# A change to a kernel

A Trainium2 kernel in raw Bass. Each change is traced through the code before it is run; then its result is given, and at the end why.

## The kernel

This version passes the check below. Parts that the changes do not touch are left out, as marked.

~~~python
from contextlib import ExitStack
import concourse.bass as bass
from concourse import mybir
F32 = mybir.dt.float32
F32R = mybir.dt.float32r
F16 = mybir.dt.float16
BF16 = mybir.dt.bfloat16
I32 = mybir.dt.int32
ALU = mybir.AluOpType
ACT = mybir.ActivationFunctionType
AX = mybir.AxisListType.X
P = 128
B, S, D = 64, 128, 256
N = B * S
HD, W = 16, 16
DC = D // P
GB = 4
GT = GB * S
NGROUP = B // GB
# ... lines 20 to 26 left out
E, TOPK, F = 8, 2, 1024
# ... lines 28 to 41 left out
WS = 64.0
WA = 16.0
NEG = -1.0e30
C_ID, C_BAND, C_VM, C_TRI, C_ONE = 0, 128, 128 + 512, 128 + 512 + 4, 128 + 512 + 4 + 128
# ... lines 46 to 48 left out
C_E8 = C_TOK + TOPK * B
# ... lines 50 to 54 left out
C_COLR = C_COL + TOPK * B
C_END = C_COLR + TOPK * B
def cnt(k, r, per=1):
    return k * (8 * per) + (r + 1) * per
def gcnt(k, r, per=1):
    return k * (2 * per) + (r // 4 + 1) * per
def build_kernel(nc, x, ctxT, gx, gf, wqT, bq, wkT, bk, wvT, bv, bvP, woP, bo, wgT, w1, w2, consts, out):
    ctx = ExitStack()
    with ctx:
        def sb(name, shape, dt=F32):
            return ctx.enter_context(nc.sbuf_tensor(name, shape, dt))
        def sem(name):
            return ctx.enter_context(nc.semaphore(name))
        xn_rows = nc.dram_tensor("xn_rows", [N + TRASH, DX], F32, kind="Internal").ap()
        w_split = nc.dram_tensor("w_split", [E, P, 2, CE], F16, kind="Internal").ap()
        cst = sb("cst", [P, C_END])
        ident = cst[:, C_ID:C_ID + P]
# ... lines 72 to 76 left out
        logits = sb("logits", [P, B, E])
        att = ctx.enter_context(ExitStack())
        def sa(name, shape, dt=F32):
            return att.enter_context(nc.sbuf_tensor(name, shape, dt))
# ... lines 81 to 86 left out
        ps_m = pa("ps_m", [P, 512])
        w_raw = sa("w_raw", [P, 3, DC, D])
        w_hl = sa("w_hl", [P, 3, 2, DC, D], F16)
        wo_sb = sa("wo_sb", [P, 2, D])
        wg_sb = sa("wg_sb", [P, DC, E])
# ... lines 92 to 97 left out
        gx_s = sa("gx_s", [P, 1])
        xg = sa("xg", [P, 2, GB, D])
        cg = sa("cg", [P, 2, DC, GT])
        c_hl = sa("c_hl", [P, 2, DC, GT], F16)
        xn = sa("xn", [P, GB, D])
        xT_hl = sa("xT_hl", [P, 2, DC, GT], F16)
        stat = sa("stat", [P, GB, 6])
        mv = sa("mv", [P, GB, 2])
        rstd = sa("rstd", [P, GB])
        full = sa("full", [P, DC, GT])
        xb = sa("xb", [P, 2, GB, D])
        q_hl = sa("q_hl", [P, 2, DC, GT], F16)
        qd = sa("qd", [P, 2, 2, DC, GT // QB, V4, QB], F16)
        kT = sa("kT", [P, 2, 2, DC, GB, KS], F16)
        vw = sa("vw", [P, 2, 2, 2, GB, D], F16)
        mx = sa("mx", [P, 16])
        es = sa("es", [P, 2, 16, SLOT])
        esum = sa("esum", [P, 16])
        rinv = sa("rinv", [P, 2, 4, 2])
        pT = sa("pT", [P, 2, 8, P], F16)
        osb = sa("osb", [P, 16, HD])
        oT = sa("oT", [P, 2, 4, QB])
        x1 = sa("x1", [P, 2, D])
        stat2 = sa("stat2", [P, 6])
# ... lines 122 to 128 stand in the diff
        eps_t = sa("eps_t", [P, GB])
        zrow = sa("zrow", [P, DX])
        mr, shift = sa("mr", [P, GB]), sa("shift", [P, GB])
        mr2, shift2 = sa("mr2", [P, 1]), sa("shift2", [P, 1])
        wp_raw = sa("wp_raw", [P, WR, PIECE])
        wp_s = sa("wp_s", [P, 2, 2, PIECE], F16)
        const_in, weights_in, bias_in = sem("const_in"), sem("weights_in"), sem("bias_in")
        wo_in = sem("wo_in")
        init_dve, init_pool, init_act = sem("init_dve"), sem("init_pool"), sem("init_act")
        x_in = [sem(f"x_in{i}") for i in range(2)]
        c_in = [sem(f"c_in{i}") for i in range(2)]
        dve_ln = sem("dve_ln")
        xn_done, xT_ps, xT_hi, xT_lo = sem("xn_done"), sem("xT_ps"), sem("xT_hi"), sem("xT_lo")
        c_hi, c_lo, xb_done = sem("c_hi"), sem("c_lo"), sem("xb_done")
        q_ps, q_hi, q_lo, qd_zero, qd_first = sem("q_ps"), sem("q_hi"), sem("q_lo"), sem("qd_zero"), sem("qd_first")
        qd_in = [sem(f"qd_in{i}") for i in range(2)]
        pads, bias_ps, bias_sum = sem("pads"), sem("bias_ps"), sem("bias_sum")
        k_ps, k_hi, k_lo = sem("k_ps"), sem("k_hi"), sem("k_lo")
        v_ps, v_hi, v_lo = sem("v_ps"), sem("v_hi"), sem("v_lo")
        v_shift = [sem(f"v_shift{i}") for i in range(2)]
        s_ps, mx_done, s_sub, e_done = sem("s_ps"), sem("mx_done"), sem("s_sub"), sem("e_done")
        sum_done = sem("sum_done")
# ... lines 151 to 157 stand in the diff
        full_done = sem("full_done")
        var_done, var2_done = sem("var_done"), sem("var2_done")
        rstd_done, rstd2_done = sem("rstd_done"), sem("rstd2_done")
        mr_done, mr2_done = sem("mr_done"), sem("mr2_done")
        shift_done, shift2_done = sem("shift_done"), sem("shift2_done")
        wp_in = [sem(f"wp_in{i}") for i in range(WR)]
        wp_out = [sem(f"wp_out{i}") for i in range(2)]
        wp_step, wp_done, wp_hi = sem("wp_step"), sem("wp_done"), sem("wp_hi")
        x_g = x.rearrange("(g b s) d -> g s b d", b=GB, s=S)
        c_g = ctxT.rearrange("(c p) (g t) -> g p c t", p=P, t=GT)
        def isint(k):
# ... lines 169 to 175 stand in the diff
        def first(g):
            return -1 if g == 1 else 2 if g == 2 else 4 * g - 7
        def at(r, lag):
            return [4 * g for g in range(1, NGROUP) if first(g) + lag == r]
        def fcnt(r, part):
            return 2 * (r // 4) + (0 if part == 0 else 1)
        def before_scores(r, lag):
            return [r + lag] if r % 4 == (-lag) % 4 and 4 <= r + lag < B else []
        w1_flat = w1.rearrange("e p c f -> e p (c f)")
        w2_flat = w2.rearrange("e p c d -> e p (c d)")
        def piece_of(k, r):
            e, m = k + r // NPIECE, r % NPIECE
            half = DC * F // PIECE
            src = w1_flat if m < half else w2_flat
            if isint(e):
                return src[e, :, (m % half) * PIECE:(m % half + 1) * PIECE], w_split[e, :, :, m * PIECE:(m + 1) * PIECE]
            return (src[bass.ds(e, 1), :, (m % half) * PIECE:(m % half + 1) * PIECE].rearrange("a p n -> p (a n)"),
                    w_split[bass.ds(e, 1), :, :, m * PIECE:(m + 1) * PIECE].rearrange("a p h n -> p (a h) n"))
        block = att.enter_context(nc.Block())
        @block.sync
        def _(sp):
            sp.dma_start(xg[:, 0], x_g[0]).then_inc(x_in[0], 16)
            sp.dma_start(cst[:, :], consts).then_inc(const_in, 16)
            for n, w in enumerate((wqT, wkT, wvT)):
# ... lines 200 to 208 left out
            sp.dma_start(wo_sb[:, :, :], woP).then_inc(wo_in, 16)
            sp.dma_start(wg_sb[:, :, :], wgT.rearrange("(c p) e -> p c e", p=P)).then_inc(wo_in, 16)
# ... lines 211 to 231 left out
                        rows = slice(64 * half + 16 * v, 64 * half + 16 * v + 16)
                        sp.dma_start(qd[rows, g, :, :, :, v].rearrange("p a c n s -> p (a c n) s"),
                                     q_hl[rows, :, :, :].rearrange("p a c (n s) -> p (a c n) s", s=QB)).then_inc(qd_in[g], 16)
            def load_x(k, r):
                g, nxt = (r // 4) % 2, r // 4 + 2
                if nxt < NGROUP:
                    sp.wait_ge(xn_done, gcnt(k, r))
                    sp.wait_ge(xb_done, gcnt(k, r))
                    sp.dma_start(xg[:, g], x_g[nxt]).then_inc(x_in[g], 16)
            def load_c(k, r):
                g, nxt = (r // 4) % 2, r // 4 + 2
                if nxt < NGROUP:
                    sp.wait_ge(c_hi, gcnt(k, r))
                    sp.wait_ge(c_lo, gcnt(k, r))
                    sp.dma_start(cg[:, g], c_g[nxt]).then_inc(c_in[g], 16)
            load_c(0, 0)
            sp.wait_ge(qd_zero, 1)
            sp.wait_ge(init_dve, 3)
            shift_v(0, 0)
            load_x(0, 0)
            def step(k, r):
                if valid(k, r, 2):
                    sp.wait_ge(wp_done, cnt(k, r - 2))
                    sp.dma_start(piece_of(k, r - 2)[1], wp_s[:, r % 2]).then_inc(wp_out[r % 2], 16)
# ... lines 256 to 261 stand in the diff
                    sp.wait_ge(x1_done, cnt(k, r - 2))
                    sp.dma_start(out[bass.ds(row, S), :], x1[:, b]).then_inc(x1_out[b], 16)
                    sp.wait_ge(xn2_done, cnt(k, r - 2))
                    sp.dma_start(xn_rows[bass.ds(row, S), 0:D], xn2[:, b]).then_inc(xn2_out[b], 16)
                for base in at(r, 2):
                    heads_of_q(k, base)
                for base in at(r, 4):
                    shift_v(k, base)
                for base in before_scores(r, 3):
                    load_x(k, base)
# ... lines 272 to 277 stand in the diff
                sp.wait_ge(xn2_out[b], 16 * (B // 2))
            for n in range(WR):
                sp.wait_ge(wp_in[n], 16 * ((B + WR - 1 - n) // WR))
            sp.wait_ge(zero_out, 32)
            for g in range(2):
                sp.wait_ge(x_in[g], 16 * (NGROUP // 2))
                sp.wait_ge(c_in[g], 16 * (NGROUP // 2))
                sp.wait_ge(qd_in[g], 128 * (NGROUP // 2 - 1 + g))
        @block.gpsimd
        def _(pool):
            pool.memset(zrow[:, :], 0.0).then_inc(init_pool, 1)
            pool.memset(mhalf[:, :], -0.5)
            pool.memset(eps_t[:, :], EPS)
            pool.memset(es[:, :, :, :], 0.0).then_inc(init_pool, 1)
            pool.wait_ge(init_pool, 2)
            def split_c(k, r):
                g = (r // 4) % 2
                pool.wait_ge(c_hi, gcnt(k, r))
                pool.tensor_tensor(c_hl[:, 1], cg[:, g], c_hl[:, 0], ALU.subtract).then_inc(c_lo, 1)
            def add_xb(k, r):
                g = (r // 4) % 2
                pool.wait_ge(x_in[g], 16 * (k + r // 8 + 1))
                pool.tensor_tensor(xb[:, g], xg[:, g], gbo[:, :].unsqueeze(1).to_broadcast([P, GB, D]), ALU.add).then_inc(xb_done, 1)
            def low_part(k, r, part):
                g = (r // 4) % 2
                pool.wait_ge(full_done, fcnt(r, part))
                if part == 0:
                    pool.tensor_tensor(xT_hl[:, 1], full[:, :, :], xT_hl[:, 0], ALU.subtract).then_inc(xT_lo, 1)
                if part == 3:
                    pool.tensor_tensor(vw[:, g, 1, 1], full[:, :, :].rearrange("p a (b d) -> p (a b) d", d=D), vw[:, g, 1, 0],
                                       ALU.subtract).then_inc(v_lo, 1)
            def rstd_in(k, r):
                pool.wait_ge(dve_ln, gcnt(k, r, 2))
                pool.tensor_tensor(var_e[:, :], mv[:, :, 1], eps_t[:, :], ALU.add).then_inc(var_done, 1)
                pool.wait_ge(var_done, gcnt(k, r))
                if not isint(k) or r >= 4:
                    pool.wait_ge(xn_done, gcnt(k, r - 4))
                pool.tensor_tensor(rstd[:, :], var_e[:, :], mhalf[:, 0:GB], ALU.pow).then_inc(rstd_done, 1)
                pool.wait_ge(rstd_done, gcnt(k, r))
                pool.tensor_tensor(mr[:, :], mv[:, :, 0], rstd[:, :], ALU.mult).then_inc(mr_done, 1)
                pool.wait_ge(mr_done, gcnt(k, r))
                pool.tensor_tensor(shift[:, :], zrow[:, 0:GB], mr[:, :], ALU.subtract).then_inc(shift_done, 1)
            def low_piece(k, r):
                b = r % 2
                pool.wait_ge(wp_hi, cnt(k, r))
                if not isint(k) or r >= 2:
                    pool.wait_ge(wp_out[b], 16 * (4 * k + r // 2))
                pool.tensor_tensor(wp_s[:, b, 1], wp_raw[:, r % WR], wp_s[:, b, 0], ALU.subtract).then_inc(wp_done, 1)
            rstd_in(0, 0)
            split_c(0, 0)
            rstd_in(0, 4)
            pool.wait_ge(init_act, 2)
            pool.tensor_scalar(gx_s[:, :], gtanh[:, 0:1], 1.0 / WA, None, ALU.mult)
            low_part(0, 0, 3)
            pool.wait_ge(bias_sum, 1)
            pool.tensor_scalar(gbo[:, :], gbo[:, :], gtanh[:, 0:1], None, ALU.mult).then_inc(init_pool, 1)
# ... lines 334 to 340 stand in the diff
                    pool.wait_ge(st2_done, cnt(k, r - 2, 2))
                    pool.tensor_tensor(var_e2[:, :], mv2[:, 1:2], eps_t[:, 0:1], ALU.add).then_inc(var2_done, 1)
                    pool.wait_ge(var2_done, cnt(k, r - 2))
                    if valid(k, r, 3):
                        pool.wait_ge(xn2_done, cnt(k, r - 3))
                    pool.tensor_tensor(rstd2[:, :], var_e2[:, :], mhalf[:, 0:1], ALU.pow).then_inc(rstd2_done, 1)
                    pool.wait_ge(rstd2_done, cnt(k, r - 2))
                    pool.tensor_tensor(mr2[:, :], mv2[:, 0:1], rstd2[:, :], ALU.mult).then_inc(mr2_done, 1)
                    pool.wait_ge(mr2_done, cnt(k, r - 2))
                    pool.tensor_tensor(shift2[:, :], zrow[:, 0:1], mr2[:, :], ALU.subtract).then_inc(shift2_done, 1)
                for base in at(r, 3):
                    low_part(k, base, 3)
                for base in at(r, 0):
                    low_part(k, base, 0)
                for base in at(r, 1):
                    split_c(k, base)
                if valid(k, r, 1):
                    low_piece(k, r - 1)
                for base in before_scores(r, 4):
                    if r >= 1:
                        pool.wait_ge(x1_done, cnt(k, r - 1))
                    add_xb(k, base)
            schedule(pool, step)
        @block.scalar
        def _(act):
            def ctx_hi(k, r):
                g = (r // 4) % 2
                act.wait_ge(c_in[g], 16 * (k + r // 8 + 1))
                if not isint(k) or r >= 4:
                    act.wait_ge(v_ps, gcnt(k, r - 4))
                act.activation(c_hl[:, 0], cg[:, g], ACT.Copy).then_inc(c_hi, 1)
            def keep_full(k, r, part):
                if part > 0:
                    act.wait_ge(xT_lo, gcnt(k, r))
                elif not isint(k) or r >= 4:
                    act.wait_ge(v_lo, gcnt(k, r - 4))
                act.activation(full[:, :, :], ps_g[:, :, :], ACT.Copy).then_inc(full_done, 1)
            def prep(k, r, part):
                g = (r // 4) % 2
                if part == 0:
                    act.wait_ge(xT_ps, gcnt(k, r))
                    act.activation(xT_hl[:, 0], ps_g[:, :, :], ACT.Copy).then_inc(xT_hi, 1)
# ... lines 383 to 395 left out
                if part == 2:
                    act.wait_ge(k_ps, gcnt(k, r))
                    src = ps_g if r >= 4 else ps_p
                    act.activation(kT[:, g, 0, :, :, KPAD:KS], src[:, :, :].rearrange("p c (b s) -> p c b s", b=GB), ACT.Copy).then_inc(k_hi, 1)
                if part == 3:
                    act.wait_ge(v_ps, gcnt(k, r))
                    act.activation(vw[:, g, 1, 0], ps_g[:, :, :].rearrange("p a (b d) -> p (a b) d", d=D), ACT.Copy).then_inc(v_hi, 1)
                    keep_full(k, r, 3)
            def norm_out(k, r, batches):
                g = (r // 4) % 2
                act.wait_ge(shift_done, gcnt(k, r))
                if not isint(k) or r >= 4:
                    act.wait_ge(xT_ps, gcnt(k, r - 4))
                for b in batches:
                    i = act.activation(xn[:, b], xg[:, g, b], ACT.Identity, bias=shift[:, b:b + 1], scale=rstd[:, b:b + 1])
                if GB - 1 in batches:
                    i.then_inc(xn_done, 1)
            def weights(k, r):
                act.wait_ge(s_sub, cnt(k, r))
                win = es[:, r % 2, :, SLOT - KW:SLOT]
                act.activation(win, win, ACT.Exp, scale=HD ** -0.5 / (WA * WA)).then_inc(e_done, 1)
            def norm2(k, r):
                b = r % 2
# ... lines 419 to 426 stand in the diff
                act.activation(wp_raw[:, n], wp_raw[:, n], ACT.Copy, scale=WS).then_inc(wp_step, 1)
                if not isint(k) or r >= 2:
                    act.wait_ge(wp_out[b], 16 * (4 * k + r // 2))
                act.wait_ge(wp_step, cnt(k, r))
                act.activation(wp_s[:, b, 0], wp_raw[:, n], ACT.Copy).then_inc(wp_hi, 1)
            norm_out(0, 0, range(GB))
            act.wait_ge(weights_in, 16 * 3)
            act.activation(w_hl[:, :, 0], w_raw[:, :], ACT.Copy, scale=WA).then_inc(init_act, 1)
            ctx_hi(0, 0)
            prep(0, 0, 0)
            act.wait_ge(bias_in, 16 * 7)
            act.activation(bv_rep[:, :, :], bv_p[:, :].unsqueeze(2).to_broadcast([P, 2, P]), ACT.Copy)
            act.activation(gtanh[:, :], gates[:, :], ACT.Tanh).then_inc(init_act, 1)
            prep(0, 0, 1)
            prep(0, 0, 2)
# ... lines 442 to 447 stand in the diff
                if valid(k, r, 0):
                    for h in range(2):
                        act.wait_ge(pT_ps, cnt(k, r, 2) - 1 + h)
                        act.activation(pT[:, 0, 4 * h:4 * h + 4], ps_p[:, h].rearrange("p (b n) -> p b n", n=P), ACT.Copy).then_inc(pT_hi, 1)
                if valid(k, r, 1):
                    act.wait_ge(oT_ps, cnt(k, r - 1))
                    for half in range(2):
# ... lines 455 to 463 stand in the diff
                    for base in at(r, 0):
                        prep(k, base, 0)
                if valid(k, r, -2):
                    weights(k, r + 2)
                for base in at(r, 1):
                    ctx_hi(k, base)
                for part in (3, 2, 1):
                    for base in at(r, part):
                        prep(k, base, part)
                if at(r, 3):
                    for base in at(r, 0):
                        prep(k, base, 0)
                if valid(k, r, 2):
                    norm2(k, r - 2)
                for base in at(r, -1):
                    norm_out(k, base, range(GB))
            schedule(act, step)
        @block.tensor
        def _(pe):
            def prep(k, r, part):
                g = (r // 4) % 2
                if part == 0:
                    pe.wait_ge(xn_done, gcnt(k, r))
# ... lines 487 to 489 left out
                    for c in range(DC):
                        for b in range(GB):
                            i = pe.transpose(ps_g[:, c, b * P:(b + 1) * P], xn[:, b, c * P:(c + 1) * P], ident)
# ... lines 493 to 535 left out
            pe.wait_ge(wo_in, 32)
            pe.wait_ge(init_act, 2)
            for v in range(2):
                i = pe.matmul(ps_m[:, 0:D], bv_rep[:, v], wo_sb[:, v], start=(v == 0), stop=(v == 1))
            i.then_inc(bias_ps, 1)
            def mask_scores(k, r):
                if not isint(k) or r >= 1:
# ... lines 543 to 569 left out
            def turn_p(k, r):
                pe.wait_ge(e_done, cnt(k, r))
                if not isint(k) or r >= 1:
                    pe.wait_ge(o_done, cnt(k, r - 1))
                for n in range(8):
                    i = pe.transpose(ps_p[:, n // 4, (n % 4) * P:(n % 4 + 1) * P],
                                     es[:, r % 2, 2 * n:2 * n + 2].rearrange("p a s -> p (a s)"), ident)
                    if n % 4 == 3:
                        i.then_inc(pT_ps, 1)
            def turn_o(k, r):
                o = osb[:, :, :].rearrange("p (j a c h) d -> p j a (c h d)", j=2, h=2, a=2)
                for qb in range(4):
                    i = pe.transpose(ps_o[0:64, qb * P:(qb + 1) * P], o[:, qb // 2, qb % 2], ident)
                i.then_inc(oT_ps, 1)
            def heads_out(k, r):
                g, b = (r // 4) % 2, r % 4
                if b == 0:
                    pe.wait_ge(v_hi, gcnt(k, r))
                    pe.wait_ge(v_lo, gcnt(k, r))
                pe.wait_ge(pT_hi, cnt(k, r, 2))
                pe.wait_ge(pT_lo, cnt(k, r, 2))
                for par in (1, 0):
                    if par == 0 and b == 0:
                        pe.wait_ge(v_shift[g], 32 * (k + r // 8 + 1))
                    for half in range(2):
                        for c in range(DC):
                            n = half * 4 + par * 2 + c
                            d0 = c * P + half * 64
                            m = par * 4 + c * 2 + half
                            for a, w in ((0, 0), (0, 1), (1, 0)):
                                for j in range(2):
                                    rows = slice(64 * j, 64 * j + 64)
                                    i = pe.matmul(ps_p[:, j, m * 64:(m + 1) * 64], pT[rows, a, n], vw[rows, g, par, w, b, d0:d0 + 64],
                                                  start=(a == 0 and w == 0), stop=(a == 1))
# ... lines 604 to 630 stand in the diff
                    pe.wait_ge(o_done, cnt(k, r - 1))
                    if valid(k, r, 2):
                        pe.wait_ge(oT_done, cnt(k, r - 2))
                if valid(k, r, 0):
# ... lines 635 to 647 stand in the diff
                for base, part in parts[:1]:
                    prep(k, base, part)
                if valid(k, r, 0):
# ... lines 651 to 658 stand in the diff
                    mask_scores(k, r + 3)
            pe.wait_ge(init_dve, 3)
            mask_scores(0, 0)
            scores(0, 0)
            mask_scores(0, 1)
            scores(0, 1)
            prep(0, 4, 0)
            mask_scores(0, 2)
            schedule(pe, step)
        @block.vector
        def _(dve):
            def norm_in(k, r, batches):
                g = (r // 4) % 2
                dve.wait_ge(x_in[g], 16 * (k + r // 8 + 1))
                for b in batches:
                    i = dve.bn_stats(stat[:, b], xg[:, g, b])
                if GB - 1 in batches:
                    i.then_inc(dve_ln, 1)
            def aggregate_in(k, r):
                for b in range(GB):
                    i = dve.bn_aggr(mv[:, b], stat[:, b])
                i.then_inc(dve_ln, 1)
            def low_q(k, r):
                dve.wait_ge(q_hi, gcnt(k, r))
                for c in range(DC):
                    i = dve.scalar_tensor_tensor(out=q_hl[:, 1, c], in0=ps_g[:, c], scalar=bq_s[:, c:c + 1], in1=q_hl[:, 0, c],
                                                 op0=ALU.add, op1=ALU.subtract)
                i.then_inc(q_lo, 1)
            def low_x(k, r):
                dve.wait_ge(xT_hi, gcnt(k, r))
                dve.tensor_tensor(xT_hl[:, 1], ps_g[:, :, :], xT_hl[:, 0], ALU.subtract).then_inc(xT_lo, 1)
            def masks_of_q(g):
                dve.wait_ge(q_lo, 1)
                for v in range(V4):
                    i = dve.tensor_scalar(qd[:, g, :, :, :, v].rearrange("p a c n s -> p (a c n) s"), q_hl[:, :, :, :].rearrange("p a c (n s) -> p (a c n) s", s=QB),
                                          vmask[:, v:v + 1], None, ALU.mult)
# ... lines 695 to 700 left out
            dve.tensor_copy(identb[:, :], ident)
            dve.tensor_copy(bandb[:, :], cst[:, C_BAND:C_BAND + 512]).then_inc(init_dve, 1)
            dve.wait_ge(init_act, 1)
            dve.scalar_tensor_tensor(out=w_hl[:, :, 1], in0=w_raw[:, :], scalar=WA, in1=w_hl[:, :, 0], op0=ALU.mult, op1=ALU.subtract).then_inc(init_dve, 1)
            low_x(0, 0)
            dve.wait_ge(bias_in, 16 * 7)
            dve.tensor_scalar(bq_s[:, :], bqk[:, 0], WA, None, ALU.mult).then_inc(pads, 1)
            dve.tensor_scalar(bk_n[:, :], bqk[:, 1], -WA, None, ALU.mult)
            dve.tensor_scalar(bv_n[:, :], bv_n[:, :], -WA, None, ALU.mult).then_inc(pads, 1)
# ... lines 710 to 722 left out
            for g in range(2):
                for c in range(DC):
                    dve.tensor_tensor(k_pad(g, c, 1), bk_b[c], k_pad(g, c, 0), ALU.subtract)
                i = dve.tensor_tensor(v_pad(g, 1), bv_b, v_pad(g, 0), ALU.subtract)
            i.then_inc(init_dve, 1)
            def low_k(k, r):
# ... lines 729 to 731 left out
                dve.tensor_tensor(kT[:, g, 1, :, :, KPAD:KS], src[:, :, :].rearrange("p c (b s) -> p c b s", b=GB),
                                  kT[:, g, 0, :, :, KPAD:KS], ALU.subtract).then_inc(k_lo, 1)
# ... lines 734 to 741 left out
            def add_bias():
                dve.wait_ge(bias_ps, 1)
                dve.tensor_tensor(gbo[:, :], ps_m[:, 0:D], gbo[:, :], ALU.add).then_inc(bias_sum, 1)
            def soft(k, r):
# ... lines 746 to 749 left out
                if r >= 2 or not isint(k):
# ... lines 751 to 753 left out
                dve.tensor_tensor(es[:, r % 2, :, SLOT - KW:SLOT], sc, mx[:, :].unsqueeze(2).to_broadcast([P, 16, KW]),
                                  ALU.subtract).then_inc(s_sub, 1)
            def low_p(k, r):
                for h in range(2):
                    dve.wait_ge(pT_hi, cnt(k, r, 2) - 1 + h)
                    dve.tensor_tensor(pT[:, 1, 4 * h:4 * h + 4], ps_p[:, h].rearrange("p (b n) -> p b n", n=P), pT[:, 0, 4 * h:4 * h + 4],
                                      ALU.subtract).then_inc(pT_lo, 1)
            def sum_weights(k, r):
                dve.wait_ge(e_done, cnt(k, r))
                dve.tensor_reduce(esum[:, :], es[:, r % 2, :, SLOT - KW:SLOT], AX, ALU.add).then_inc(sum_done, 1)
            def invert_sums(k, r):
                dve.wait_ge(sum_done, cnt(k, r))
                if not isint(k) or r >= 1:
                    dve.wait_ge(o_done, cnt(k, r - 1))
                dve.reciprocal(rinv[:, :, :, :].rearrange("p j x h -> p h x j"), esum[:, :].rearrange("p (h x j) -> p h x j", h=2, j=2)).then_inc(rinv_done, 1)
            def take_o(k, r):
                dve.wait_ge(rinv_done, cnt(k, r))
                dve.wait_ge(o_ps, cnt(k, r))
                if not isint(k) or r >= 1:
                    dve.wait_ge(oT_ps, cnt(k, r - 1))
                o = ps_p[:, :, :].rearrange("p a (n d) -> p (a n) d", d=64)
                for v in range(V4):
                    rows = slice(32 * v, 32 * v + 32)
                    i = dve.tensor_tensor(osb[rows], o[rows, :, v * HD:(v + 1) * HD],
                                          rinv[rows].rearrange("p j x h -> p (j x h)").unsqueeze(2).to_broadcast([32, 16, HD]), ALU.mult)
                i.then_inc(o_done, 1)
            def residual(k, r):
                b, g = r % 2, (r // 4) % 2
# ... lines 782 to 789 stand in the diff
                    dve.wait_ge(xn2_done, cnt(k, r - 2))
                dve.scalar_tensor_tensor(out=x1[:, b], in0=ps_m[:, 0:D], scalar=gx_s[:, 0:1], in1=xb[:, g, r % 4],
                                         op0=ALU.mult, op1=ALU.add).then_inc(x1_done, 1)
            def stats2(k, r):
                b = r % 2
                dve.wait_ge(x1_done, cnt(k, r))
                dve.bn_stats(stat2[:, :], x1[:, b]).then_inc(st2_done, 1)
            def aggregate2(k, r):
# ... lines 798 to 804 stand in the diff
                    if valid(k, r, 3):
                        dve.wait_ge(shift2_done, cnt(k, r - 3))
                if valid(k, r, 0):
                    sum_weights(k, r)
                if valid(k, r, 2):
                    aggregate2(k, r - 2)
                if valid(k, r, 0):
                    low_p(k, r)
                    invert_sums(k, r)
                if valid(k, r, -2):
                    soft(k, r + 2)
                if valid(k, r, 0):
# ... lines 817 to 824 stand in the diff
                    norm_in(k, base, (0, 1))
                for base in at(r, -2):
                    if base > 8:
                        norm_in(k, base, (2, 3))
                for base in at(r, 1):
                    low_q(k, base)
                for base in at(r, 2):
                    low_k(k, base)
                for base in at(r, -2):
                    if base == 8:
                        norm_in(k, base, range(GB))
                    dve.wait_ge(dve_ln, gcnt(k, base, 2) - 1)
                    dve.wait_ge(shift_done, gcnt(k, base - 4))
# ... lines 838 to 843 stand in the diff
        att.close()
        route_and_experts(nc, ctx, cst, gtanh, logits, xn_rows, w_split, out)
def route_and_experts(nc, ctx, cst, gtanh, logits, xn_rows, w_split, out):
    def sb(name, shape, dt=F32):
        return ctx.enter_context(nc.sbuf_tensor(name, shape, dt))
    def sem(name):
        return ctx.enter_context(nc.semaphore(name))
    ident = cst[:, C_ID:C_ID + P]
    KT = TOPK * B
    idx_all = sb("idx_all", [P, ST + SPARE], I32)
    pick = sb("pick", [P, ST + SPARE, TOPK])
    etab = sb("etab", [P, NT], I32)
    w_sb = sb("we_sb", [P, E, 2, CE], F16)
    w_in = sem("w_in")
    def load_expert(sp, e):
        sp.dma_start(w_sb[:, e], w_split[e]).then_inc(w_in, 16)
    with ExitStack() as rt:
        def sr(name, shape, dt=F32):
            return rt.enter_context(nc.sbuf_tensor(name, shape, dt))
        oh = sr("oh", [P, TOPK, B, E], BF16)
        trib, oneb = sr("trib", [P, P], BF16), sr("oneb", [P, P], BF16)
        lg2 = sr("lg2", [P, B, E])
        tmp = sr("tmp", [P, B, E])
        top = sr("top", [P, TOPK, B])
        eid = sr("eid", [P, TOPK, B])
        io8 = sr("io8", [P, E])
        dlt, ex, den, inv = sr("dlt", [P, B]), sr("ex", [P, B]), sr("den", [P, B]), sr("inv", [P, B])
        prob = sr("prob", [P, B, DX - D])
# ... lines 872 to 877 left out
        ntile, before, base, last = sr("ntile", [P, E]), sr("before", [P, E, E]), sr("base", [P, E]), sr("last", [P, E])
# ... lines 879 to 885 left out
        i128, ist = sr("i128", [P, P], F16), sr("ist", [P, ST], F16)
        late, spot = sr("late", [P, ST]), sr("spot", [P, ST])
        NB = 8
        at_row = sr("at_row", [P, NB, P], F16)
        at_col = sr("at_col", [P, NB, 2, ST], F16)
# ... lines 891 to 901 left out
        def bc(ap):
            return ap.unsqueeze(2).to_broadcast([P, B, E])
# ... lines 904 to 917 left out
        def _(act):
            act.activation(trib[:, :], cst[:, C_TRI:C_TRI + P], ACT.Copy)
            act.activation(oneb[:, :], cst[:, C_ONE:C_ONE + P], ACT.Copy).then_inc(wide_done, 1)
            act.activation(i128[:, :], cst[:, C_I128:C_I128 + P], ACT.Copy)
            act.activation(ist[:, :], cst[:, C_I160:C_I160 + ST], ACT.Copy).then_inc(wide_done, 1)
            act.wait_ge(dlt_done, 1)
            act.activation(ex[:, :], dlt[:, :], ACT.Exp).then_inc(exp_done, 1)
            def token_col(t, j):
                act.activation(at_col[:, j, 1], at_col[:, j, 0], ACT.Copy, scale=toks[:, bass.ds(t, 1)]).then_inc(tok_done, 1)
# ... lines 927 to 934 left out
        def _(dve):
# ... lines 936 to 940 left out
            iota = cst[:, C_E8:C_E8 + E].unsqueeze(1).to_broadcast([P, B, E])
            then(dve.tensor_scalar(io8[:, :], cst[:, C_E8:C_E8 + E], float(E), None, ALU.add))
            src = logits[:, :, :]
            for k in range(TOPK):
                then(dve.tensor_reduce(top[:, k], src, AX, ALU.max))
                then(dve.tensor_tensor(tmp[:, :, :], src, bc(top[:, k]), ALU.is_equal))
                then(dve.scalar_tensor_tensor(out=tmp[:, :, :], in0=tmp[:, :, :], scalar=-float(E),
                                              in1=io8[:, :].unsqueeze(1).to_broadcast([P, B, E]), op0=ALU.mult, op1=ALU.add))
# ... lines 949 to 951 left out
                if k == 0:
                    then(dve.scalar_tensor_tensor(out=lg2[:, :, :], in0=oh[:, 0], scalar=-3.0e38, in1=src, op0=ALU.mult, op1=ALU.add))
                    src = lg2[:, :, :]
            dve.tensor_tensor(dlt[:, :], top[:, 1], top[:, 0], ALU.subtract).then_inc(dlt_done, 1)
# ... lines 956 to 962 left out
            then(dve.tensor_tensor(before[:, :, :], ntile[:, :].unsqueeze(1).to_broadcast([P, E, E]),
                                   cst[:, C_LT8:C_LT8 + E * E].rearrange("p (a b) -> p a b", b=E), ALU.mult))
# ... lines 965 to 971 left out
            dve.tensor_scalar(prob[:, :, 0], inv[:, :], gtanh[:, 1:2], 1.0 / WS, ALU.mult, ALU.mult).then_inc(prob_done, 1)
            dve.wait_ge(prob_done, 1)
            dve.tensor_tensor(prob[:, :, 1], prob[:, :, 0], ex[:, :], ALU.mult).then_inc(prob_done, 1)
            dve.wait_ge(sums_ps, 1)
            then(dve.tensor_tensor(own[:, :, :].rearrange("p t e -> p (t e)"), ps_pre[:, :, :].rearrange("p a b -> p (a b)"),
                                   oh[:, :, :, :].rearrange("p k t e -> p (k t e)"), ALU.mult))
            then(dve.tensor_reduce(rank[:, :], own[:, :, :], AX, ALU.add))
            dve.tensor_scalar(valid_t[:, :], rank[:, :], float(CAP), None, ALU.is_lt)
            then(dve.tensor_tensor(own_base[:, :, :], oh_t, base[:, :].unsqueeze(1).to_broadcast([P, KT, E]), ALU.mult))
            then(dve.tensor_reduce(tbase[:, :], own_base[:, :, :], AX, ALU.add))
            then(dve.scalar_tensor_tensor(out=slot_f[:, :], in0=tbase[:, :], scalar=float(MT), in1=rank[:, :], op0=ALU.mult, op1=ALU.add))
# ... lines 983 to 989 left out
            then(dve.scalar_tensor_tensor(out=hi_f[:, :], in0=hi_f[:, :], scalar=1.0, in1=valid_t[:, :], op0=ALU.add, op1=ALU.mult))
            dve.tensor_tensor(tokv[:, :], cst[:, C_TOK:C_TOK + KT], tr_f[:, :], ALU.subtract)
            then(dve.tensor_scalar(hi_f[:, :], hi_f[:, :], -1.0, None, ALU.add))
            then(dve.tensor_tensor(toks[:, :], tokv[:, :], col_r[:, :], ALU.mult))
            dve.wait_ge(wide_done, 2)
            def hot(t, j):
                dve.tensor_scalar(at_row[:, j], i128[:, :], lo_f[:, bass.ds(t, 1)], None, ALU.is_equal)
                dve.tensor_scalar(at_col[:, j, 0], ist[:, :], hi_f[:, bass.ds(t, 1)], col_v[:, bass.ds(t, 1)], ALU.is_equal, ALU.mult).then_inc(hot_done, 1)
# ... lines 998 to 1010 left out
            dve.tensor_scalar(late[:, :], ps_tab[:, 0:ST], -float(B), None, ALU.is_lt)
            then(dve.scalar_tensor_tensor(out=spot[:, :], in0=ps_tab[:, 0:ST], scalar=float(S), in1=cst[:, C_PB:C_PB + ST], op0=ALU.mult, op1=ALU.add))
            dve.tensor_copy(pick[:, 0:ST, 0], late[:, :])
            then(dve.scalar_tensor_tensor(out=spot[:, :], in0=late[:, :], scalar=float(N), in1=spot[:, :], op0=ALU.mult, op1=ALU.add))
            dve.tensor_scalar(pick[:, 0:ST, 1], late[:, :], -1.0, 1.0, ALU.mult, ALU.add)
            dve.tensor_tensor(idx_all[:, 0:ST], spot[:, :], ps_tab[:, ST:2 * ST], ALU.add)
        @block.tensor
        def _(pe):
# ... lines 1019 to 1027 left out
            for k in range(TOPK):
                for e in range(E):
                    i = pe.matmul(ps_pre[:, k].rearrange("p (t e) -> p t e", e=E)[:, :, e], tot_rows[:, e],
                                  trib[:, k * B:(k + 1) * B], start=False, stop=(e == E - 1))
# ... lines 1032 to 1051 left out
    x_hl = sb("xe_hl", [P, 2, SUB, 2, D], F16)
    xT = sb("xe_T", [P, 2, 2, DC, MT], F16)
    r_sb = sb("r_sb", [P, 2, 2 * MT])
    sq_sb = sb("sq_sb", [P, 2, 2 * MT])
    h_hl = sb("h_hl", [P, HR, 2, 2 * MT], F16)
# ... lines 1057 to 1088 left out
    def _(pool):
        def gather(t, b, q):
# ... lines 1091 to 1096 left out
            for s in range(SUB):
                pool.indirect_dma_start(rows_in[:, b, s], None, xn_rows,
                                        bass.IndirectOffsetOnAxis(ap=idx_st[:, q, s:s + 1], axis=0)).then_inc(g_in[b], 16)
        def scatter(t, b, q):
            if given(t, 1):
                pool.wait_ge(y_out, 16 * SUB * t)
            for s in range(SUB):
                pool.wait_ge(ye_sb, SUB * t + s + 1)
                pool.sem_inc(pool_turn, 1)
                pool.indirect_dma_start(out, bass.IndirectOffsetOnAxis(ap=idx_st[:, q, s:s + 1], axis=0),
# ... lines 1107 to 1120 left out
    def _(act):
        def x_hi(t, b):
# ... lines 1123 to 1125 left out
            act.activation(x_hl[:, b, :, 0], rows_in[:, b, :, 0:D], ACT.Copy).then_inc(xe_hi, 1)
        def evac(t, b, q):
# ... lines 1128 to 1130 left out
            for s in range(SUB):
# ... lines 1132 to 1135 left out
                act.activation(y_sb[:, b, s], ps_y[:, b, s, 0:D], ACT.Copy, scale=p_st[:, q, s:s + 1]).then_inc(ye_sb, 1)
        def step(t, b, q):
            for c in range(NCH):
# ... lines 1139 to 1144 left out
                act.activation(r_sb[:, c % 2], ps_h[:, c % 2], ACT.Relu, scale=1.0 / WS).then_inc(relu_done, 1)
# ... lines 1146 to 1155 left out
    def _(pe):
        def weights(v, hl, at, n):
            return w_sb[:, bass.ds(v, 1), hl, at:at + n].rearrange("p a n -> p (a n)")
# ... lines 1159 to 1186 left out
        def expert_of(t):
            return pe.value_load(etab[0:1, t:t + 1] if isinstance(t, int) else etab[0:1, bass.ds(t, 1)], min_val=0, max_val=E - 1)
# ... lines 1189 to 1203 left out
    def _(dve):
        def stage(t, q):
            dve.tensor_copy(idx_st[:, q], idx_all[:, bass.ds(t * SUB, SUB)]).then_inc(staged, 1)
        def scale_rows(t, b, q):
            dve.tensor_tensor(p_two[:, :, :], rows_in[:, b, :, D:D + 2], pick[:, bass.ds(t * SUB, SUB)], ALU.mult).then_inc(p_mul, 1)
            dve.wait_ge(p_mul, t + 1)
            dve.tensor_reduce(p_st[:, q], p_two[:, :, :], AX, ALU.add).then_inc(p_done, 1)
        def x_lo(t, b):
# ... lines 1212 to 1214 left out
            dve.tensor_tensor(x_hl[:, b, :, 1], rows_in[:, b, :, 0:D], x_hl[:, b, :, 0], ALU.subtract).then_inc(xe_lo, 1)
        def step(t, b, q):
            for c in range(NCH):
                n = NCH * t + c
                dve.wait_ge(relu_done, n + 1)
                dve.tensor_tensor(sq_sb[:, c % 2], r_sb[:, c % 2], r_sb[:, c % 2], ALU.mult).then_inc(sq_done, 1)
                dve.wait_ge(sq_done, n + 1)
                dve.wait_ge(h_hi, n + 1)
                dve.tensor_tensor(h_hl[:, c % HR, 1], sq_sb[:, c % 2], h_hl[:, c % HR, 0], ALU.subtract).then_inc(h_lo, 1)
# ... lines 1224 to 1236 left out
def pack_constants():
# ... lines 1238 to 1255 left out
    c[:, C_TOK:C_TOK + TOPK * B] = p[:, None]
# ... lines 1257 to 1261 left out
    c[:, C_COL:C_COL + TOPK * B] = np.arange(TOPK * B)[None] - TOPK * B
    c[:, C_COLR:C_COLR + TOPK * B] = 1.0 / c[:, C_COL:C_COL + TOPK * B]
    return c
def kernel(x, ctx_1024, g_xattn, g_ffn, L0_xattn_Wq, L0_xattn_bq, L0_xattn_Wk, L0_xattn_bk, L0_xattn_Wv, L0_xattn_bv,
# ... lines 1266 to 1298 left out
    return r.results[0]["out_rows"][:N].reshape(B, S, D)
~~~

## The check

Each version is built for the chip and then run in the instruction-level simulator with its race detector on. The run must end, and the outputs must be finite and agree with the reference within bounds. A version can fail by a data race, a semaphore race, a deadlock, NaN or inf, wrong values, a read of memory that it has not written, or a refusal by the build. The simulator fills memory that was never written with NaN and refuses most reads of bytes that still belong to an earlier tile.

## Change 1, to the kernel above

~~~diff
--- before.py
+++ after.py
@@ -122,7 +122,9 @@
         mv2 = sa("mv2", [P, 2])
         rstd2 = sa("rstd2", [P, 1])
         xn2 = sa("xn2", [P, 2, D])
-        x2T = sa("x2T", [P, DC, P])
+        x2_hl = sa("x2_hl", [P, 2, 2, D], F16)
+        x2T = sa("x2T", [P, 2, 2 * DC, P], F16)
+        wg_hl = sa("wg_hl", [P, 2, DC, E], F16)
         var_e = sa("var_e", [P, GB])
         var_e2 = sa("var_e2", [P, 1])
         mhalf = sa("mhalf", [P, GB])
@@ -151,7 +153,9 @@
         pT_ps, pT_hi, pT_lo, rinv_done = sem("pT_ps"), sem("pT_hi"), sem("pT_lo"), sem("rinv_done")
         o_ps, o_done, oT_ps, oT_done = sem("o_ps"), sem("o_done"), sem("oT_ps"), sem("oT_done")
         y_ps, x1_done, st2_done, xn2_done = sem("y_ps"), sem("x1_done"), sem("st2_done"), sem("xn2_done")
-        x2T_ps, x2T_done, lg_ps, lg_done = sem("x2T_ps"), sem("x2T_done"), sem("lg_ps"), sem("lg_done")
+        x2_hi, x2_lo, lg_ps, lg_done = sem("x2_hi"), sem("x2_lo"), sem("lg_ps"), sem("lg_done")
+        x2T_in = [sem(f"x2T_in{i}") for i in range(2)]
+        wg_hi, wg_lo = sem("wg_hi"), sem("wg_lo")
         x1_out = [sem(f"x1_out{i}") for i in range(2)]
         xn2_out = [sem(f"xn2_out{i}") for i in range(2)]
         zero_out = sem("zero_out")
@@ -169,7 +173,7 @@
             return isinstance(k, int)
         def valid(k, r, lag):
             return not isint(k) or (8 * k + r - lag >= 0 and 8 * k + r - lag < B)
-        LAGS = 3
+        LAGS = 4
         def schedule(eng, step):
             for r in range(B + LAGS):
                 step(0, r)
@@ -256,6 +260,13 @@
                     if valid(k, r, -1):
                         n = (r + 1) % WR
                         sp.dma_start(wp_raw[:, n], piece_of(k, r + 1)[0]).then_inc(wp_in[n], 16)
+                if valid(k, r, 3):
+                    b = (r - 3) % 2
+                    sp.wait_ge(x2_hi, cnt(k, r - 3))
+                    sp.wait_ge(x2_lo, cnt(k, r - 3))
+                    if valid(k, r, 5):
+                        sp.wait_ge(lg_ps, cnt(k, r - 5))
+                    sp.dma_start_transpose(x2T[:, b], x2_hl[:, b].rearrange("p h d -> p (h d)")).then_inc(x2T_in[b], 16)
                 if valid(k, r, 2):
                     b = r % 2
                     row = (8 * k + r - 2) * S
@@ -272,6 +283,8 @@
                 for base in at(r, 2):
                     load_c(k, base)
             schedule(sp, step)
+            for b in range(2):
+                sp.wait_ge(x2T_in[b], 16 * (B // 2))
             for b in range(2):
                 sp.wait_ge(wp_out[b], 16 * (B // 2))
                 sp.wait_ge(x1_out[b], 16 * (B // 2))
@@ -334,7 +347,15 @@
             pool.wait_ge(init_pool, 3)
             add_xb(0, 0)
             low_part(0, 4, 0)
+            def low_x2(k, r):
+                b = r % 2
+                pool.wait_ge(x2_hi, cnt(k, r))
+                if r >= 2:
+                    pool.wait_ge(x2T_in[b], 16 * (r // 2))
+                pool.tensor_tensor(x2_hl[:, b, 1], xn2[:, b], x2_hl[:, b, 0], ALU.subtract).then_inc(x2_lo, 1)
             def step(k, r):
+                if valid(k, r, 3):
+                    low_x2(k, r - 3)
                 for base in at(r, -1):
                     rstd_in(k, base)
                 if valid(k, r, 2):
@@ -419,8 +440,12 @@
                 act.wait_ge(shift2_done, cnt(k, r))
                 if not isint(k) or r >= 2:
                     act.wait_ge(xn2_out[b], 16 * (4 * k + r // 2))
-                    act.wait_ge(x2T_ps, cnt(k, r - 2))
+                    act.wait_ge(x2_lo, cnt(k, r - 2))
                 act.activation(xn2[:, b], x1[:, b], ACT.Identity, bias=shift2[:, 0:1], scale=rstd2[:, 0:1]).then_inc(xn2_done, 1)
+                act.wait_ge(xn2_done, cnt(k, r))
+                if r >= 2:
+                    act.wait_ge(x2T_in[b], 16 * (r // 2))
+                act.activation(x2_hl[:, b, 0], xn2[:, b], ACT.Copy).then_inc(x2_hi, 1)
             def high_piece(k, r):
                 b, n = r % 2, r % WR
                 act.wait_ge(wp_in[n], 16 * (r // WR + 1))
@@ -442,6 +467,8 @@
             prep(0, 0, 3)
             norm_out(0, 4, range(GB))
             weights(0, 0)
+            act.wait_ge(wo_in, 32)
+            act.activation(wg_hl[:, 0], wg_sb[:, :, :], ACT.Copy, scale=WS).then_inc(wg_hi, 1)
             prep(0, 4, 0)
             weights(0, 1)
             def step(k, r):
@@ -455,9 +482,6 @@
                         i = act.activation(oT[64 * half:64 * half + 64], ps_o[0:64, :].rearrange("p (q v s) -> p v q s", q=4, v=V4)[:, 2 * half:2 * half + 2],
                                            ACT.Copy)
                     i.then_inc(oT_done, 1)
-                if valid(k, r, 3):
-                    act.wait_ge(x2T_ps, cnt(k, r - 3))
-                    act.activation(x2T[:, :, :], ps_m[:, D:2 * D].rearrange("p (c n) -> p c n", c=DC), ACT.Copy).then_inc(x2T_done, 1)
                 if valid(k, r, 1):
                     high_piece(k, r - 1)
                 if not at(r, 3):
@@ -604,27 +628,25 @@
                 i.then_inc(o_ps, 1)
             def project_o(k, r):
                 pe.wait_ge(oT_done, cnt(k, r))
-                if not isint(k) or r >= 2:
-                    pe.wait_ge(x2T_done, cnt(k, r - 2))
                 if not isint(k) or r >= 1:
                     pe.wait_ge(x1_done, cnt(k, r - 1))
                 else:
                     pe.wait_ge(bias_sum, 1)
-                if not isint(k) or r >= 3:
-                    pe.wait_ge(lg_done, cnt(k, r - 3))
+                if r >= 4:
+                    pe.wait_ge(lg_done, cnt(k, r - 4))
                 for v in range(2):
                     i = pe.matmul(ps_m[:, 0:D], oT[:, v].rearrange("p q s -> p (q s)"), wo_sb[:, v], start=(v == 0), stop=(v == 1))
                 i.then_inc(y_ps, 1)
-            def turn_x2(k, r):
+            def route(k, r):
+                pe.wait_ge(x2T_in[r % 2], 16 * (r // 2 + 1))
+                if r >= 1:
+                    pe.wait_ge(lg_done, cnt(k, r - 1))
+                else:
+                    pe.wait_ge(wg_lo, 1)
                 for c in range(DC):
-                    i = pe.transpose(ps_m[:, D + c * P:D + (c + 1) * P], xn2[:, r % 2, c * P:(c + 1) * P], ident)
-                i.then_inc(x2T_ps, 1)
-            def route(k, r):
-                pe.wait_ge(x2T_done, cnt(k, r))
-                if not isint(k) or r >= 1:
-                    pe.wait_ge(lg_done, cnt(k, r - 1))
-                for c in range(DC):
-                    i = pe.matmul(ps_m[:, D:D + E], x2T[:, c], wg_sb[:, c], start=(c == 0), stop=(c == DC - 1))
+                    for a, w in ((0, 0), (0, 1), (1, 0)):
+                        i = pe.matmul(ps_m[:, D:D + E], x2T[:, r % 2, a * DC + c], wg_hl[:, w, c], start=(c == 0 and a == 0 and w == 0),
+                                      stop=(c == DC - 1 and a == 1))
                 i.then_inc(lg_ps, 1)
             def step(k, r):
                 if valid(k, r, 1):
@@ -635,13 +657,6 @@
                     turn_p(k, r)
                 if valid(k, r, 1):
                     turn_o(k, r - 1)
-                if valid(k, r, 3):
-                    pe.wait_ge(xn2_done, cnt(k, r - 3))
-                    if valid(k, r, 2):
-                        pe.wait_ge(x1_done, cnt(k, r - 2))
-                    if not isint(k) or r >= 4:
-                        pe.wait_ge(lg_done, cnt(k, r - 4))
-                    turn_x2(k, r - 3)
                 if valid(k, r, -2):
                     scores(k, r + 2)
                 parts = [(base, part) for part in (3, 2, 1, 0) for base in at(r, part)]
@@ -651,8 +666,8 @@
                     heads_out(k, r)
                 if valid(k, r, 1):
                     project_o(k, r - 1)
-                if valid(k, r, 3):
-                    route(k, r - 3)
+                if valid(k, r, 4):
+                    route(k, r - 4)
                 for base, part in parts[1:]:
                     prep(k, base, part)
                 if valid(k, r, -3):
@@ -782,8 +797,8 @@
                 if isint(k) and k == 0 and r == 0:
                     dve.wait_ge(init_pool, 3)
                 dve.wait_ge(y_ps, cnt(k, r))
-                if not isint(k) or r >= 2:
-                    dve.wait_ge(lg_ps, cnt(k, r - 2))
+                if r >= 3:
+                    dve.wait_ge(lg_ps, cnt(k, r - 3))
                 dve.wait_ge(xb_done, gcnt(k, r))
                 if not isint(k) or r >= 2:
                     dve.wait_ge(x1_out[b], 16 * (4 * k + r // 2))
@@ -798,7 +813,7 @@
                 dve.bn_aggr(mv2[:, :], stat2[:, :]).then_inc(st2_done, 1)
             def keep_logits(k, r):
                 dve.wait_ge(lg_ps, cnt(k, r))
-                dve.tensor_copy(logits[:, bass.ds(8 * k + r, 1)].rearrange("p a e -> p (a e)"), ps_m[:, D:D + E]).then_inc(lg_done, 1)
+                dve.tensor_scalar(logits[:, r], ps_m[:, D:D + E], 1.0 / WS, None, ALU.mult).then_inc(lg_done, 1)
             def step(k, r):
                 if valid(k, r, 2):
                     dve.wait_ge(st2_done, cnt(k, r - 2, 2) - 1)
@@ -817,8 +832,8 @@
                     take_o(k, r)
                 if valid(k, r, 1):
                     residual(k, r - 1)
-                if valid(k, r, 3):
-                    keep_logits(k, r - 3)
+                if valid(k, r, 4):
+                    keep_logits(k, r - 4)
                 if valid(k, r, 1):
                     stats2(k, r - 1)
                 for base in at(r, -3):
@@ -838,6 +853,8 @@
                     aggregate_in(k, base)
             soft(0, 0)
             add_bias()
+            dve.wait_ge(wg_hi, 1)
+            dve.scalar_tensor_tensor(out=wg_hl[:, 1], in0=wg_sb[:, :, :], scalar=WS, in1=wg_hl[:, 0], op0=ALU.mult, op1=ALU.subtract).then_inc(wg_lo, 1)
             soft(0, 1)
             schedule(dve, step)
             dve.wait_ge(lg_done, B)
~~~

### Trace

1. The hunks in order.
 - Buffers: x2_hl [P,2,2,D] F16, x2T becomes [P,2,4,P] F16, and wg_hl [P,2,2,8] F16 is new.
 - Semaphores: x2T_ps and x2T_done go; x2_hi, x2_lo, x2T_in[2], wg_hi and wg_lo come. LAGS goes from 3 to 4.
 - SP: a transposing DMA at lag 3, plus final waits.
 - Pool: low_x2 at lag 3.
 - Act: norm2 adds the high half; wg_hl[:,0] is written in the prologue; the copy of x2T out of ps_m goes.
 - PE: turn_x2 and its waits go; route moves to lag 4 with six fp16 matmuls into ps_m[:, D:D+E]; the project_o waits change.
 - DVE: the residual wait, keep_logits with 1/WS at lag 4, and wg_hl[:,1] in the prologue.

2. Space. x2_hl adds 2048 B, x2T goes from 1024 to 2048 B, and wg_hl adds 64 B, so 3136 B per partition in all. The full total cannot be formed, because QB, KS, WR and some constants are left out. The large printed buffers (qd 32 KiB, vw 16 KiB, xg, cg, xb and es 8 KiB each) suggest a total well under the roughly 208 KiB usable, and the growth is small.

3. Is the transpose legal and laid out right? The source is `x2_hl[:, b]` as [128, 512] fp16, and the destination is x2T[:, b], [128, 4, 128], in SBUF. The Trainium skill's DMA page asks for HWDGE, an SBUF destination, a 2-byte dtype, a partition count that is a multiple of 16 and 32-byte alignment. SP issues it, and the two slots are 1024 B each. Column j*128+p of token n goes to out[p, j, n], with j = h*DC + c. Route reads `x2T[:, r % 2, a * DC + c]`, which is the same index. The printed code has one transposing stream, SP, so the two-stream corruption does not arise from it.

4. Is x2_hl safe against reuse? Take i=0: act writes half 0 at act step 2, pool writes half 1 at pool step 3, and SP transposes at SP step 3 after x2_hi≥1 and x2_lo≥1. At i=2 act waits for `x2_lo` ≥ 1 (pool has finished reading half 0 and xn2[0]) and x2T_in[0] ≥ 16 (transpose 0 has landed). Pool also waits for 16. At i=31, slot 1, both wait for 16*15; transposes 1,3,...,29 are 15. At i=63 the figure is 16*31, and odd indices 1..61 are 31. Each count is exact.

5. Can two DMAs in flight fill one x2T_in? Transpose i+2 is issued only after `sp.wait_ge(lg_ps, cnt(k, r - 5))`, with i+2 = r-3, hence lg_ps ≥ i+1. That needs route(i), which itself waited for `16 * (r // 2 + 1)`. So transpose i has fully landed before i+2 starts, and one slot never holds two. The same wait protects x2T[b] from being overwritten under route(i). The first guarded step is r=5, index 2, slot 0, waiting for route(0); indices 0 and 1 need nothing.

6. xn2: its readers are now the store and pool. norm2(i) waits for xn2_out[b] and x2_lo(i-2). The extra ACTIVATE reads xn2 on its own engine after `act.wait_ge(xn2_done, cnt(k, r))`, so the same-engine read is fenced.

7. The bank of ps_m is 512 fp32, one whole bank, so PE writes must not meet DVE reads anywhere in it. At PE step r with i=r-1, project_o(i) waits for x1_done(i-1) and, from i=4, for lg_done(i-4); route(i-4) was issued in the step before, so no reader is outstanding. For i=1..3 no earlier route exists. Then route(i-3) is issued and waits for lg_done(i-4). Can residual(i) read while route(i-3) writes? `if r >= 3: dve.wait_ge(lg_ps, cnt(k, r - 3))` closes it, starting exactly at i=3 with route(0).

8. The tail: at step 64, project_o(63) and route(60) run, residual(63) waits for lg_ps 61, then keep_logits(60) follows. At step 65 route(61) waits for lg_done(60), which the DVE raises after residual(63) in its FIFO. Steps 66 and 67 are route(62) and route(63), each behind the previous lg_done. Step 67 has valid(k,r,4) with index 63; the other lags fall outside, and at(67, ...) is empty, since first(15)=53. `lg_done, B` is reached.

9. Accumulation flags. Start is set only at c=0,a=0,w=0, and stop at c=1,a=1, which is the last of six. The start clears bits for the bank, but project_o's group has already stopped and its data stays, by the PSUM page of the Trainium skill. Both operands are fp16: [128,128] and [128,8], output [128,8] fp32. No group is left open.

10. wg_hl: act waits for wo_in ≥ 32, both transfers on that semaphore, then writes the high half and increments wg_hi. DVE waits for wg_hi, which carries wo_in with it, and writes the low half. Route(0) waits for wg_lo. Could the DVE prologue lock? wg_hi follows norm_out(0,4) and weights(0,0). The latter needs soft(0,0), issued earlier. The former needs pool's rstd_in(0,4), whose statistics must come earlier: the printed lines between soft(0,0) and schedule hold none, and at(r,-2) never yields base 4 for r≥0. The exact line is left out. PE's prologue does not need soft(0,1) to reach prep(0,4,0) on the printed lines.

11. Is there a cycle in the steady state? DVE residual(r-1) at step r needs PE route(r-4) at step r, which needs transpose(r-4) at SP step r-1. That needs pool's head of step r-1, act step r-2, and PE route(r-6) at step r-2. Act norm2(r-2) at step r needs pool's shift2(r-2) in step r, behind low_x2(r-3), whose x2_hi comes from act step r-1. Act also needs x2T_in(r-4) from SP step r-1. Pool's add_xb at step r waits for x1_done(r-1), which needs nothing later than SP step r-1. Residual's x1_out(r-3) is issued at SP step r-1, after that transpose. Every edge goes to an earlier step or an earlier point of the same one.

12. Do removed waits uncover anything? turn_x2's x1_done(r-2) and lg_done(r-4) guarded ps_m[:, D:2D], now written only by route. oT reuse rests on oT_ps(r-1), which PE raises after project_o(r-2) in order. The removed xn2_done wait guarded only the transpose's read. Some scores and prep waits are left out, but nothing printed leans on the removed ones.

13. Values. hi·hi + hi·lo + lo·hi drops only a product near 2^-22 relative. wg is scaled by 64 in both halves, and `1.0 / WS` undoes it. The Act scale is applied to wg_sb, and the DVE forms WS*wg − high, which is consistent. x is unscaled. A top-2 flip is possible only for near ties.

14. Weighing: no fault has been found. The riskiest new access is the transpose's write of x2T[b] over what route reads, closed by `sp.wait_ge(lg_ps, cnt(k, r - 5))`; next comes residual's read beside route in one bank, closed by lg_ps(r-3). The remaining doubt is the builder's acceptance of the transpose's 3-D output, and routing ties. The forecast is a pass.

Verdict before the run: it passes the check (chance of passing: 81 in 100).

### Result

The version passed the check. It also gave the right result on a Trainium2 chip.

## Why change 1 passed

A near version failed with a data race:

~~~text
PsumBankConflict: PSUM bank conflict (core 0): DVE READ(ps_m) and the earlier PE WRITE(ps_m) both use PSUM bank 7, partitions 0-31, and nothing orders them: the earlier instruction is PE instruction #806 and engine DVE is only synchronized with PE instructions through #800.
Prior Instruction I-4958 :  PE Matmult out=[dt.float32@ps_m_set+256:[[512, 128], [1, 8]]] in=[dt.float16@wg_hl_set+8:[[32, 128], [1, 8]], dt.float16@x2T_set+384:[[1024, 128], [1, 128]]] start_tensor_calc=False stop_tensor_calc=True tile_size=(128, 128) tile_position=(0, 0)  update:S[lg_ps]++1
[cut]
~~~

From that version to this one (the hunks that bear on the fault; 5 others are left out):

~~~diff
--- before.py
+++ after.py
@@ -631,9 +633,11 @@
                 else:
                     pe.wait_ge(bias_sum, 1)
+                if r >= 4:
+                    pe.wait_ge(lg_done, cnt(k, r - 4))
                 for v in range(2):
                     i = pe.matmul(ps_m[:, 0:D], oT[:, v].rearrange("p q s -> p (q s)"), wo_sb[:, v], start=(v == 0), stop=(v == 1))
                 i.then_inc(y_ps, 1)
             def route(k, r):
-                pe.wait_ge(x2T_in, 16 * (r + 1))
+                pe.wait_ge(x2T_in[r % 2], 16 * (r // 2 + 1))
                 if r >= 1:
                     pe.wait_ge(lg_done, cnt(k, r - 1))
@@ -794,4 +798,6 @@
                     dve.wait_ge(init_pool, 3)
                 dve.wait_ge(y_ps, cnt(k, r))
+                if r >= 3:
+                    dve.wait_ge(lg_ps, cnt(k, r - 3))
                 dve.wait_ge(xb_done, gcnt(k, r))
                 if not isint(k) or r >= 2:
~~~

The bank behind `ps_m` is the weak place. `residual` and `keep_logits` read it on DVE, while `project_o` and `route` write it on PE. In one step PE issues project_o(i) and then route(i-3), so the `y_ps` increment that releases residual(i) comes before the route matmuls. The columns differ (0:D against D:D+E), but the bank is the same. The rule is on the skill's PSUM page, which says to guard by bank and quadrant and not by address, and the message enforces it.

The near version had no `dve.wait_ge(lg_ps, cnt(k, r - 3))` in `residual`. Its message names a write with `update:S[lg_ps]++1` as PE #806, with DVE ordered only through #800. Those numbers fit the six matmuls of one `route` after the last `project_o` matmul. The DVE reader is not named; it is likely `residual`. The added wait starts at r = 3, where route(0) is the first to follow. The kernel before the change had `dve.wait_ge(lg_ps, cnt(k, r - 2))` there.

The reverse direction, project_o(i+1) writing while keep_logits(i-3) reads, is held by `pe.wait_ge(lg_done, cnt(k, r - 4))`, also new against the near version. Its absence alone was not run.

The trace in hindsight. The forecast was right. Step 7 decided it: it put both PE writers and both DVE readers in one bank and closed each direction with the two waits the near version lacked, with counts that recompute (residual(3) waits for `lg_ps` 1, residual(63) for 61). The pass on simulator and chip settles the two doubts of step 14, acceptance of the transpose's 3-D output and routing ties on this input. Step 10 rested partly on left-out lines for the input statistics, and step 2 could not form the full total.

To carry over. When a consumer matmul moves to a later step but still shares a PSUM bank with another result, recompute the lag in every wait on both sides: the reader's wait for the last matmul issued into that bank, and the writer's wait for the last read.
